# A change to a kernel

A Trainium2 kernel in raw Bass. Each change is traced through the code before it is run; then its result is given, and at the end why.

## The inputs

From the reference program:

~~~python
kernel_name = 'mk_cond_resid_d1_seqx_r2_c37050'
_drawn_inputs = setup_inputs
def setup_inputs(seed: int=0):
    np.random.seed(seed)
    _w = jnp.asarray
    def _rec_inputs():
        import jax
        import jax.numpy as jnp
        _rk = jax.random.key(seed)
        x = 7.22e-05 + 1 * jax.random.normal(jax.random.fold_in(_rk, 1), (8, 512, 1024), jnp.float32)
        _lenS = 512 - jax.random.randint(jax.random.fold_in(_rk, 7), (8,), 0, max(1, 512 // 4) + 1, jnp.int32)
        _lenS2 = 512 - jax.random.randint(jax.random.fold_in(_rk, 8), (8,), 0, max(1, 512 // 4) + 1, jnp.int32)
        cond_2048 = jax.random.bernoulli(jax.random.fold_in(_rk, 11), 0.5063, (8, 1024)).astype(jnp.float32)
        return (x, cond_2048)
    x, cond_2048 = _rec_inputs()
    def _L0_cond_setup():
        import jax, jax.numpy as jnp
        import numpy as np
        NH = 8
        NEG = -1e+30
        key = jax.random.key(seed)
        k1, k2, k3, k4 = jax.random.split(key, 4)
        B, D, T = (4, 512, 1024)
        x = jax.random.normal(k1, (B, D, T), dtype=jnp.float32)
        mask = jax.random.randint(k2, (B, T), 0, 2).astype(jnp.float32)
        lim = float(np.sqrt(6.0 / (D + D)))
        Wq = jax.random.uniform(k3, (D, D), dtype=jnp.float32, minval=-lim, maxval=lim)
        Wo = jax.random.uniform(k4, (D, D), dtype=jnp.float32, minval=-lim, maxval=lim)
        return {'x': x, 'mask': mask, 'Wq': Wq, 'Wo': Wo}
    _L0_cond_all = _L0_cond_setup()
    _L0_cond_in = {k: v for k, v in _L0_cond_all.items() if k in ('Wq', 'Wo')}
    del _L0_cond_all
    return {'x': x, 'cond_2048': cond_2048, 'L0_cond_Wq': _L0_cond_in['Wq'], 'L0_cond_Wo': _L0_cond_in['Wo']}
def setup_inputs(seed=0):
    import zlib
    import numpy as np
    out = dict(_drawn_inputs(seed))
    spreads = {}
    factors = {}
    for name, (base, spread) in spreads.items():
        noise = np.random.default_rng([zlib.crc32(name.encode()), seed]).standard_normal(out[name].shape)
        drawn = base * np.exp(spread * noise) if base else spread * noise
        out[name] = jnp.asarray(drawn.astype(out[name].dtype))
    for name, factor in factors.items():
        out[name] = (out[name] * factor).astype(out[name].dtype)
    return out
~~~

## The kernel

This version passes the check below. Parts that the changes do not touch are left out, as marked.

~~~python
from contextlib import ExitStack
import concourse.bass as bass
from concourse import mybir
F32 = mybir.dt.float32
F32R = mybir.dt.float32r
F16 = mybir.dt.float16
I32 = mybir.dt.int32
ALU = mybir.AluOpType
ACT = mybir.ActivationFunctionType
AX = mybir.AxisListType
P = 128
NB, D, T, NH, DK = 8, 512, 1024, 8, 64
NT = T // P
NC = D // P
NP = NH // 2
# ... lines 16 to 19 left out
SEMS = ["wq", "wo", "mask", "iota", "consts", "counts", "prefix", "ready", "chain",
        "ones", "wq_hi", "wo_hi", "w_lo", "idx",
        "xsum", "xbar_mm", "mh", "ml", "qb_mm", "qb", "qh", "ql", "const", "constd", "xadd",
        "xt_mm", "xh", "xl", "q_mm", "km", "off", "pad", "tq", "th", "z", "tl", "tv_mm", "v",
        "mx_mm", "mx", "mxp", "tb_mm", "nm", "s_mm", "exp", "acc", "pv", "den_mm",
        "den", "num", "rd", "ctx", "sel", "ctx_hi", "ctx_lo", "y_mm", "y", "xm0", "xm1"]
# ... lines 26 to 28 left out
class Eng:
# ... lines 30 to 32 left out
    def wait_ge(self, sem, value):
        if value > self.met.get(sem.name, 0):
            self.e.wait_ge(sem, value)
            self.met[sem.name] = value
class Plan:
    def __init__(self, nc, sb, stack, tag, width, narrow):
        W = self.W = width
        KT = self.KT = -(-W // P)
        KW = self.KW = KT * P
        self.narrow = narrow
        self.rows = [min(P, W - kt * P) for kt in range(KT)]
        self.keys = self.rows[:-1] + [65] if narrow else self.rows
# ... lines 45 to 47 left out
        self.U = 2 * KT
        self.nM = 4 if narrow else 2
        self.nP = 5 if narrow else 4
        self.nV = 3 if narrow else 1
        self.nQ = 2 if narrow else 4
# ... lines 53 to 59 stand in the diff
        self.P4 = [t(f"Plast{i}", [P, W], F32) for i in range(2 if narrow else 0)]
        self.rd = t("rd", [P, W], F32)
        self.cf = t("cf", [P, W], F32)
        self.acc = [t(f"acc{i}", [P, W], F32) for i in range(self.nS)]
        self.xh = t("xh", [P, NC, WX], F32R)
        self.xl = t("xl", [P, NC, WX], F32R)
        if narrow:
            self.ch = t("ctx_h", [P, NP, KW], F32R)
            self.cl = t("ctx_l", [P, NP, KW], F32R)
            self.mh, self.ml = self.xh[:, :, W:WX], self.xl[:, :, W:WX]
        else:
            self.ch, self.cl = self.xh, self.xl
            self.mh = t("xbar_h", [P, NC, 4], F32R)[:, :, :]
            self.ml = t("xbar_l", [P, NC, 4], F32R)[:, :, :]
        self.qb = t("qbar", [P, 2, NP, 4], F32)
        self.V = [t(f"V{i}", [P, KT, P], F32) for i in range(self.nV)]
        self.xs = [t(f"xs{i}", [P, D], F32) for i in range(self.nX)]
        self.xm = [t(f"xm{i}", [P, D], F32) for i in range(2)]
        self.xsum = t("xsum", [P, D], F32)
        self.const = t("const", [P, D], F32) if narrow else None
        self.km = t("km", [P, WX], F32)
# ... lines 81 to 87 left out
        self.mx = t("mx", [P, 2, 2 * NT], F32)
        self.off = t("off", [1, W], F32)
    def slot(self, b, kt):
        if not self.narrow:
            return kt
        return (b % 2) * 5 + kt if kt < 5 else 5 + kt
# ... lines 94 to 97 left out
    def p(self, g, kt, e):
        if self.narrow:
            return self.P4[e] if kt == self.KT - 1 else self.Pb[(8 * g + 2 * kt + e) % self.nP]
        return self.Pb[self.unit(g, kt, e) % self.nP]
    def p_before(self, g, kt, e):
        if self.narrow and kt == self.KT - 1:
            return g - 1, kt, e
        n = 8 if self.narrow else self.U
        g0, k = divmod(n * g + 2 * kt + e - self.nP, n)
        return g0, k // 2, k % 2
    def added(self, g, kt, e):
        return 2 * (self.KT - 1) * g + 2 * (kt - 1) + e + 1
# ... lines 110 to 113 left out
    def plane(self, i, n, lo, hi, rows):
        return self.M[i][rows, n * self.W + lo:n * self.W + hi]
# ... lines 116 to 123 left out
def attention_kernel(nc: bass.Bass, xt: bass.AP, maskp: bass.AP, wqt: bass.AP, wot: bass.AP,
                     wqn: bass.AP, out: bass.AP, narrow: int = NARROW):
    with ExitStack() as ctx:
        def sb(name, shape, dt, stack=ctx):
            return stack.enter_context(nc.sbuf_tensor(name, shape, dt))
        S = {n: ctx.enter_context(nc.semaphore("s_" + n)) for n in SEMS}
        G0 = ctx.enter_context(nc.psum_tensor("G0", [P, 1024], F32))
        G1 = ctx.enter_context(nc.psum_tensor("G1", [P, 1024], F32))
# ... lines 132 to 167 left out
        with ExitStack() as st:
            pn = Plan(nc, sb, st, "n", narrow, True)
        with ExitStack() as st:
            pw = Plan(nc, sb, st, "w", T, False)
# ... lines 172 to 190 left out
        def pe_prepare(e):
# ... lines 192 to 194 left out
            e.matmul(G1[:, 0:64], ones16[:, :], m16[:, :], start=True, stop=True).then_inc(S["prefix"])
        def dve_prepare(e):
# ... lines 197 to 209 left out
            tot = G1[:, 0:64].rearrange("p (b t) -> p b t", b=NB)
# ... lines 211 to 242 left out
        class Pe:
            def __init__(self, e, c):
                self.e, self.w, self.c = e, Eng(e), c
                self.bank = [None, None]
# ... lines 247 to 262 stand in the diff
                self.take(1)
                for k in range(NC):
                    ins = e.matmul(G1[:, 512 + 4 * k:516 + 4 * k], c.xsum[:, k * P:(k + 1) * P], ones[:, 0:4],
                                   start=True, stop=True)
                ins.then_inc(S["xbar_mm"])
                self.bank[1] = (S["ml"], b + 1)
            def q(self, g, f):
                e, w, c = self.e, self.w, self.c
                b, p = divmod(g, NP)
                w.wait_ge(S["xl"], c.KT * (b + 1))
                w.wait_ge(S["ml"], b + 1)
                w.wait_ge(S["w_lo"], 1)
                self.take(f)
                n = 0
                for k in range(NC):
                    for xx, ww in ((c.xh, wq_h), (c.xl, wq_h), (c.xh, wq_l)):
                        ins = e.matmul(G1[:, 512 * f:512 * f + c.HQ], ww[:, k, p * P:(p + 1) * P],
                                       xx[:, k, f * c.HQ:(f + 1) * c.HQ], start=n == 0, stop=n == 11)
                        n += 1
                self.bank[f] = (S["tq"], g + 1)
                if f:
                    ins.then_inc(S["q_mm"])
            def qbar(self, b):
                e, w, c = self.e, self.w, self.c
                w.wait_ge(S["ml"], b + 1)
                w.wait_ge(S["w_lo"], 1)
                self.take(0)
                for p in range(NP):
                    n = 0
                    for k in range(NC):
                        for xx, ww in ((c.mh, wq_h), (c.ml, wq_h), (c.mh, wq_l)):
                            ins = e.matmul(G1[:, 4 * p:4 * p + 4], ww[:, k, p * P:(p + 1) * P], xx[:, k, :],
# ... lines 295 to 297 left out
                self.bank[0] = (S["qb"], b + 1)
            def tv(self, g):
                e, w, c = self.e, self.w, self.c
                w.wait_ge(S["tq"], g + 1)
                self.take(0)
                self.take(1)
                for kt in range(c.KT):
                    ins = e.transpose(G1[0:c.keys[kt], kt * P:(kt + 1) * P],
                                      c.Tq[g % c.nQ][:, kt * P:kt * P + c.keys[kt]], ident[:, :])
                ins.then_inc(S["tv_mm"])
                self.bank = [(S["v"], g + 1)] * 2
            def mx(self, g, kt, h):
                e, w, c = self.e, self.w, self.c
                z, R = c.Z[h], c.rows[kt]
                u = c.unit(g, kt, h)
                w.wait_ge(S["ones"], 1)
                w.wait_ge(S["z"], 2 * g + h + 1)
                w.wait_ge(S["mx"], u)
                w.wait_ge(S["nm"], g)
                for f in range(2):
                    ins = e.matmul(G0[0:R, 512 * f:512 * f + c.HW], z[:, kt * P:kt * P + R],
                                   z[:, f * c.HW:(f + 1) * c.HW], start=True, stop=True)
                ins.then_inc(S["mx_mm"])
            def tb(self, g):
                e, w, c = self.e, self.w, self.c
                w.wait_ge(S["mxp"] if c.narrow else S["mx"], g + 1 if c.narrow else c.U * (g + 1))
                e.transpose(G0[0:c.U, 0:P], c.mx[:, g % 2, 0:c.U], ident[:, :]).then_inc(S["tb_mm"])
            def s(self, g, kt, h):
                e, w, c = self.e, self.w, self.c
                i, R, t = c.buf(g, h), c.rows[kt], c.unit(g, kt, h)
# ... lines 328 to 331 left out
                k0, k1 = kt * P, kt * P + R
                for f in range(2):
                    q0, q1 = f * c.HW, (f + 1) * c.HW
                    e.matmul(E[0:R, 512 * f:512 * f + c.HW], c.plane(i, 1, k0, k1, slice(0, DK + 2)),
                             c.plane(i, 2, q0, q1, slice(0, DK + 2)), start=True, stop=False)
                    ins = e.matmul(E[0:R, 512 * f:512 * f + c.HW], c.A[i][:, k0:k1],
                                   c.plane(i, 0, q0, q1, slice(0, P)), start=False, stop=True)
                ins.then_inc(S["s_mm"])
            def pv(self, g, kt):
                e, w, c = self.e, self.w, self.c
                R = c.keys[kt]
                w.wait_ge(S["exp"], c.unit(g, kt, 1) + 1)
                w.wait_ge(S["v"], g + 1)
                if R == 65:
                    w.wait_ge(S["pad"], 2 * (g // NP + 1))
                if kt == 0 and g:
                    w.wait_ge(S["num"], g)
                for f in range(2):
                    for h in range(2):
                        ins = e.matmul(O[DK * h:DK * (h + 1), 512 * f:512 * f + c.HW],
                                       c.V[g % c.nV][0:R, kt, DK * h:DK * (h + 1)],
                                       c.p(g, kt, h)[0:R, f * c.HW:(f + 1) * c.HW],
                                       start=kt == 0, stop=kt == c.KT - 1)
                ins.then_inc(S["pv"])
            def den(self, g):
                e, w, c = self.e, self.w, self.c
                w.wait_ge(S["acc"], c.added(g, c.KT - 1, 1))
                self.take(0)
                self.take(1)
                for f in range(2):
                    for h in range(2):
                        ins = e.matmul(G1[DK * h:DK * (h + 1), 512 * f:512 * f + c.HW], ones[:, 0:DK],
                                       c.acc[(2 * g + h) % c.nS][:, f * c.HW:(f + 1) * c.HW], start=True, stop=True)
                ins.then_inc(S["den_mm"])
# ... lines 366 to 372 stand in the diff
                    w.wait_ge(S["ql"], b + 1)
                self.take(i)
                m = 0
                for p in range(NP):
                    for cc, ww in ((c.ch, wo_h), (c.cl, wo_h), (c.ch, wo_l)):
                        ins = e.matmul(G1[:, 512 * i:512 * i + D], cc[:, p, kt * P:(kt + 1) * P], ww[:, p, :],
                                       start=m == 0, stop=m == 11)
                        m += 1
                ins.then_inc(S["y_mm"])
                self.bank[i] = (S["y"], c.KT * b + n + 1)
        class Act:
            def __init__(self, e, c):
                self.e, self.w, self.c = e, Eng(e), c
            def weights(self):
                e, w = self.e, self.w
                w.wait_ge(S["wq"], 16)
# ... lines 389 to 398 stand in the diff
                        w.wait_ge(S["y_mm"], c.KT * b)
                part = G1[:, 512 * i:512 * i + D].rearrange("p (c n) -> p c n", c=NC)[:, :, 0:R]
                e.activation(c.xh[:, :, kt * P:kt * P + R], part, ACT.Copy).then_inc(S["xh"])
            def mean(self, b):
                e, w, c = self.e, self.w, self.c
                w.wait_ge(S["xbar_mm"], b + 1)
                if b:
                    w.wait_ge(S["q_mm"], NP * b)
                    if not c.narrow:
                        w.wait_ge(S["qb_mm"], b)
                e.activation(c.mh, G1[:, 512:528].rearrange("p (k n) -> p k n", k=NC), ACT.Copy,
                             scale=1.0 / T).then_inc(S["mh"])
            def qbar(self, b):
# ... lines 412 to 415 left out
                e.activation(c.qb[:, b % 2, :, :], G1[:, 0:16].rearrange("p (k n) -> p k n", k=NP),
                             ACT.Copy).then_inc(S["qb"])
            def qh(self, b):
                e, w, c = self.e, self.w, self.c
                w.wait_ge(S["qb"], NP * (b + 1))
                if b:
                    w.wait_ge(S["y_mm"], c.KT * (b - 1) + 1)
                e.activation(c.ch[:, :, c.W:c.KW], c.qb[:, b % 2, :, 0:1].to_broadcast([P, NP, c.KW - c.W]),
                             ACT.Copy).then_inc(S["qh"])
            def const(self, b):
                e, w, c = self.e, self.w, self.c
                w.wait_ge(S["y_mm"], c.KT * b + 1)
                if b:
                    w.wait_ge(S["constd"], 16 * b)
                    w.wait_ge(S["xadd"], len(c.last) * b)
                e.activation(c.const[DK:P, :], G1[DK:P, 0:D], ACT.Copy).then_inc(S["const"])
            def th(self, g):
                e, w, c = self.e, self.w, self.c
                w.wait_ge(S["tq"], g + 1)
                if g:
                    w.wait_ge(S["tl"], g)
                    for h in range(2):
                        i = c.buf(g - 1, h)
                        w.wait_ge(S[f"m{i}"], 48 * c.fills(g - 1))
                        w.wait_ge(S[f"a{i}"], 32 * c.fills(g - 1))
                e.activation(c.Th[:, :], c.Tq[g % c.nQ][:, 0:c.W], ACT.Copy).then_inc(S["th"])
            def z(self, g, h):
# ... lines 443 to 446 left out
                part = slice(DK * h, DK * h + DK)
                e.activation(c.Z[h][part, :], c.Tq[g % c.nQ][part, 0:c.W], ACT.Copy).then_inc(S["z"])
            def v(self, g):
                e, w, c = self.e, self.w, self.c
                v, full = c.V[g % c.nV], c.W // P
                w.wait_ge(S["tv_mm"], g + 1)
                if g >= c.nV:
                    w.wait_ge(S["pv"], c.KT * (g - c.nV + 1))
                ins = e.activation(v[:, 0:full, :], G1[:, 0:full * P].rearrange("p (t n) -> p t n", n=P), ACT.Copy)
                if full < c.KT:
                    ins = e.activation(v[0:c.keys[full], full, :], G1[0:c.keys[full], full * P:c.KW], ACT.Copy)
                ins.then_inc(S["v"])
            def nm(self, g):
# ... lines 460 to 464 left out
                e.activation(c.nm[g % 2][:, :], G0[0:c.U, 0:P], ACT.Copy, scale=-1.0).then_inc(S["nm"])
            def exp(self, g, kt, h):
                e, w, c = self.e, self.w, self.c
                t, R = c.unit(g, kt, h), c.rows[kt]
                g0, k0, h0 = c.p_before(g, kt, h)
                if g0 >= 0:
                    w.wait_ge(S["pv"], c.KT * g0 + k0 + 1)
# ... lines 472 to 475 left out
                e.activation(c.halves_sb(c.p(g, kt, h))[0:R], c.halves(E)[0:R], ACT.Exp, scale=SCALE).then_inc(S["exp"])
            def den(self, g):
# ... lines 478 to 483 left out
                e.activation(c.halves_sb(c.rd), c.halves(G1), ACT.Copy).then_inc(S["den"])
            def num(self, g):
                e, w, c = self.e, self.w, self.c
                w.wait_ge(S["pv"], c.KT * (g + 1))
                if g:
                    w.wait_ge(S["ctx_lo"], g)
                e.activation(c.halves_sb(c.cf), c.halves(O), ACT.Copy).then_inc(S["num"])
            def ctx(self, g):
                e, w, c = self.e, self.w, self.c
                b, p = divmod(g, NP)
# ... lines 494 to 497 left out
                if c.narrow and b:
                    w.wait_ge(S["y_mm"], c.KT * b)
                if not c.narrow:
                    w.wait_ge(S["q_mm"], NP * (b + 1))
                e.activation(c.ch[:, p, 0:c.W], c.cf[:, :], ACT.Copy).then_inc(S["ctx_hi"])
        class Dve:
            def __init__(self, e, c):
                self.e, self.w, self.c = e, Eng(e), c
            def begin(self):
                e, c = self.e, self.c
                for i in range(c.nM):
                    e.memset(c.M[i][DK:DK + 2, c.W:2 * c.W + c.KW].bitcast(F32), 1.0)
                e.memset(c.Z[0][DK:P, :].bitcast(F32), 0.0)
                e.memset(c.Z[1][0:DK, :].bitcast(F32), 0.0)
                if c.narrow:
                    e.memset(c.km[:, c.W:], 1.0)
                e.memset(c.mx[:, :, :], 0.0).then_inc(S["ones"])
            def weights(self):
                e, w = self.e, self.w
                w.wait_ge(S["wq_hi"], 1)
                e.tensor_tensor(wq_l[:, :, :], wq_f[:, :, :], wq_h[:, :, :].bitcast(F32),
                                ALU.subtract).then_inc(S["w_lo"])
# ... lines 520 to 529 stand in the diff
            def km(self, b):
                e, c = self.e, self.c
                e.tensor_scalar(c.km[:, 0:c.W], row16[:, 0:c.W], cnt[:, b:b + 1], None, ALU.is_lt).then_inc(S["km"])
            def pad(self, b):
                e, w, c = self.e, self.w, self.c
                for h in range(2):
                    if b:
                        w.wait_ge(S["pv"], c.KT * NP * b)
                        w.wait_ge(S["acc"], c.added(NP * b - 1, c.KT - 1, h))
                    e.tensor_scalar(c.P4[h][DK:DK + 1, :], row16[DK:DK + 1, 0:c.W], cnt[DK:DK + 1, b:b + 1], None,
                                    ALU.is_ge).then_inc(S["pad"])
            def off(self, b):
                e, w, c = self.e, self.w, self.c
                if b:
                    for h in range(2):
                        w.wait_ge(S[f"m{c.buf(NP * b - 1, h)}"], 48 * c.fills(NP * b - 1))
                e.tensor_scalar(c.off[:, :], row16[0:1, 0:c.W], live[:, b:b + 1], NEG, ALU.is_ge,
                                ALU.mult).then_inc(S["off"])
            def tq(self, g):
                e, w, c = self.e, self.w, self.c
                w.wait_ge(S["q_mm"], g + 1)
                w.wait_ge(S["km"], g // NP + 1)
# ... lines 552 to 557 left out
                e.tensor_tensor(c.halves_sb(c.Tq[g % c.nQ]), c.halves_q(G1), c.halves_sb(c.km),
                                ALU.mult).then_inc(S["tq"])
            def qb(self, g):
                e, w, c = self.e, self.w, self.c
                b, p = divmod(g, NP)
# ... lines 563 to 581 left out
            def mx(self, g, kt, h):
                e, w, c = self.e, self.w, self.c
                u, R = c.unit(g, kt, h), c.rows[kt]
                w.wait_ge(S["mx_mm"], u + 1)
                w.wait_ge(S["ones"], 1)
                if g >= 2 and u % c.U == 0:
                    w.wait_ge(S["tb_mm"], g - 1)
                k = h * c.KT + kt
                e.reduce_max(c.mx[0:R, g % 2, k:k + 1], c.halves(G0)[0:R], AX.XY).then_inc(S["mx"])
            def mxp(self, g):
                e, w, c = self.e, self.w, self.c
                w.wait_ge(S["mx"], c.U * (g + 1))
                m = c.mx[:, g % 2, 0:c.U].rearrange("p (h k) -> p h k", h=2)
                e.scalar_tensor_tensor(out=m, in0=drop[:, g // NP, None, 0:c.KT].to_broadcast([P, 2, c.KT]), scalar=-NEG,
                                       in1=m, op0=ALU.mult, op1=ALU.add).then_inc(S["mxp"])
            def rd(self, g, i):
                e, w, c = self.e, self.w, self.c
                n = c.W // 4
                w.wait_ge(S["den"], g + 1)
                e.reciprocal(c.rd[:, i * n:(i + 1) * n], c.rd[:, i * n:(i + 1) * n]).then_inc(S["rd"])
            def ctx(self, g):
                e, w, c = self.e, self.w, self.c
                w.wait_ge(S["rd"], 4 * (g + 1))
                w.wait_ge(S["num"], g + 1)
                e.tensor_tensor(c.cf[:, :], c.cf[:, :], c.rd[:, :], ALU.mult).then_inc(S["ctx"])
# ... lines 607 to 612 left out
            def sel(self, g):
                e, w, c = self.e, self.w, self.c
                b, p = divmod(g, NP)
                w.wait_ge(S["ctx"], g + 1)
                w.wait_ge(S["qb"], b + 1)
                e.tensor_tensor(c.cf[:, :], c.cf[:, :], c.km[:, :], ALU.mult).then_inc(S["sel"])
                e.tensor_scalar(c.rd[:, :], c.km[:, :], -1.0, 1.0, ALU.mult, ALU.add).then_inc(S["sel"])
                w.wait_ge(S["sel"], 3 * g + 2)
                e.scalar_tensor_tensor(out=c.cf[:, :], in0=c.rd[:, :], scalar=c.qb[:, b % 2, p, 0:1], in1=c.cf[:, :],
                                       op0=ALU.mult, op1=ALU.add).then_inc(S["sel"])
            def mean(self, b, i):
                e, w, c = self.e, self.w, self.c
                for k in (0, 1) if i == 1 else (i,):
                    w.wait_ge(S[f"xm{k % 2}"], 16 * (4 * b + k // 2 + 1))
                if i == 1 and b:
                    w.wait_ge(S["xbar_mm"], b)
                if i > 1:
                    w.wait_ge(S["xsum"], 7 * b + i - 1)
                before = c.xm[0] if i == 1 else c.xsum
                e.tensor_tensor(c.xsum[:, :], before[:, :], c.xm[i % 2][:, :], ALU.add).then_inc(S["xsum"])
            def ml(self, b):
                e, w, c = self.e, self.w, self.c
                w.wait_ge(S["mh"], b + 1)
                e.scalar_tensor_tensor(out=c.ml, in0=G1[:, 512:528].rearrange("p (k n) -> p k n", k=NC),
                                       scalar=1.0 / T, in1=c.mh.bitcast(F32), op0=ALU.mult,
# ... lines 638 to 644 stand in the diff
                    w.wait_ge(S["const"], b + 1)
                    w.wait_ge(S[f"x{c.slot(b, kt)}"], 16 * c.use(b, kt))
                e.tensor_tensor(x[:, :], G1[:, 512 * i:512 * i + D], x[:, :], ALU.add).then_inc(S["y"])
            def xadd(self, b, kt):
                e, w, c = self.e, self.w, self.c
                x = c.xs[c.slot(b, kt)]
                w.wait_ge(S["const"], b + 1)
                w.wait_ge(S["constd"], 16 * (b + 1))
                w.wait_ge(S[f"x{c.slot(b, kt)}"], 16 * c.use(b, kt))
                e.tensor_tensor(x[:, :], x[:, :], c.const[:, :], ALU.add).then_inc(S["xadd"])
        class Pool:
# ... lines 656 to 661 left out
            def gather(self, b, kt):
                e, w, c = self.e, self.w, self.c
                s, n = c.slot(b, kt), c.use(b, kt)
                w.wait_ge(S["idx"], 16 * (b + 1))
                if n > 1:
                    w.wait_ge(S[f"o{s}"], 16 * (n - 1))
                e.indirect_dma_start(
                    out=c.xs[s][:, :], out_offset=None, in_=xt,
                    in_offset=bass.IndirectOffsetOnAxis(ap=idx[:, b, kt:kt + 1], axis=0)).then_inc(S[f"x{s}"], 16)
            def store(self, b, kt):
# ... lines 672 to 678 stand in the diff
                    out=out, out_offset=bass.IndirectOffsetOnAxis(ap=idx[:, b, kt:kt + 1], axis=0),
                    in_=c.xs[s][:, :], in_offset=None).then_inc(S[f"o{s}"], 16)
            def acc(self, g, kt, h):
                e, w, c = self.e, self.w, self.c
                t, R, a = c.unit(g, kt, h), c.keys[kt], c.acc[(2 * g + h) % c.nS]
                w.wait_ge(S["exp"], t + 1)
                if R == 65:
                    w.wait_ge(S["pad"], 2 * (g // NP) + h + 1)
# ... lines 687 to 693 left out
                e.tensor_tensor(a[0:R, :], c.p(g, kt, h)[0:R, :], before[0:R, :], ALU.add).then_inc(S["acc"])
            def end(self):
                c = self.c
                for b in (NB - 2, NB - 1):
                    for kt in range(NT):
                        self.w.wait_ge(S[f"o{c.slot(b, kt)}"], 16 * c.use(b, kt))
        class Sp:
# ... lines 701 to 706 left out
            def mean(self, b, i):
                e, w, c = self.e, self.w, self.c
                if i > 1 or b:
                    w.wait_ge(S["xsum"], 7 * b + max(1, i - 2) if i > 1 else 7 * b)
                e.dma_start(c.xm[i % 2][:, :], xt[b * T + i * P:b * T + (i + 1) * P, :]).then_inc(S[f"xm{i % 2}"], 16)
            def const(self, b):
                e, w, c = self.e, self.w, self.c
                w.wait_ge(S["const"], b + 1)
                e.dma_start(c.const[0:DK, :], c.const[DK:P, :]).then_inc(S["constd"], 16)
            def load(self, g, h):
                e, w, c = self.e, self.w, self.c
                i = c.buf(g, h)
                src = slice(DK * h, DK * h + DK)
# ... lines 720 to 723 left out
                if g0 >= 0:
                    w.wait_ge(S["s_mm"], c.unit(g0, c.KT - 1, h) + 1)
                e.dma_start(c.planes(i, slice(0, DK)).bitcast(F32),
                            hi[:, None, :].to_broadcast([DK, 3, c.W])).then_inc(S[f"m{i}"], 16)
                e.dma_start(c.A[i][DK:P, :].bitcast(F32), hi).then_inc(S[f"a{i}"], 16)
                w.wait_ge(S["tl"], g + 1)
                e.dma_start(c.plane(i, 0, 0, c.W, slice(DK, P)).bitcast(F32), lo).then_inc(S[f"m{i}"], 16)
                e.dma_start(c.A[i][0:DK, :].bitcast(F32), lo).then_inc(S[f"a{i}"], 16)
                w.wait_ge(S["off"], g // NP + 1)
                e.dma_start(c.plane(i, 1, 0, c.W, slice(DK + 1, DK + 2)).bitcast(F32),
                            c.off[:, :]).then_inc(S[f"m{i}"], 16)
            def nm(self, g, h):
                e, w, c = self.e, self.w, self.c
                i = c.buf(g, h)
                w.wait_ge(S["nm"], g + 1)
                w.wait_ge(S["ones"], 1)
                if g >= c.nM // 2:
                    w.wait_ge(S["s_mm"], c.unit(g - c.nM // 2, c.KT - 1, h) + 1)
# ... lines 742 to 748 stand in the diff
        def batch(b):
# ... lines 750 to 757 stand in the diff
            u = Pe(e, pn)
            u.mean(0)
            for g in STEPS:
                b, p = divmod(g, NP)
                for j in range(10):
                    of = g + 2 if j >= 8 else g + 1
                    if here(g):
                        u.s(g, j // 2, j % 2)
                    if here(g) and j >= 3 and j % 2:
# ... lines 767 to 791 stand in the diff
            u = Act(e, pn)
            u.weights()
# ... lines 794 to 811 stand in the diff
                    if here(g):
# ... lines 813 to 819 stand in the diff
                        u.ctx(g - 1)
                    if p == 2 and batch(b) and j == 9:
                        u.qh(b)
        def dve_narrow(e):
            u = Dve(e, pn)
            u.begin()
            u.weights()
            for i in range(1, NT):
                u.mean(0, i)
            u.km(0)
            u.off(0)
            for g in STEPS:
# ... lines 832 to 886 stand in the diff
                u.gather(0, kt)
            for g in STEPS:
                b, p = divmod(g, NP)
# ... lines 890 to 903 stand in the diff
                        u.order(b + 2, j)
            u.end()
        def sp_narrow(e):
            u = Sp(e, pn)
            u.mean(0, 0)
            u.mean(0, 1)
            u.idx(0)
            for i in range(2, NT):
                u.mean(0, i)
            u.idx(1)
            for i in range(2):
                u.mean(1, i)
            for g in STEPS:
                b, p = divmod(g, NP)
                if p == 1 and batch(b - 1):
                    u.const(b - 1)
                if p == 0 and b > 0 and batch(b + 1):
                    u.idx(b + 1)
                for h in range(2):
                    if here(g + 1):
                        u.nm(g + 1, h)
                for h in range(2):
                    if here(g + 2):
                        u.load(g + 2, h)
                if p == 1 and b >= 0 and batch(b + 2):
                    u.mean(b + 2, 0)
                    u.mean(b + 2, 1)
                if p == 2 and batch(b + 2):
                    u.mean(b + 2, 2)
                    u.mean(b + 2, 3)
                if p == 3 and batch(b + 2):
                    u.mean(b + 2, 4)
                    u.mean(b + 2, 5)
                if p == 0 and b >= 0 and batch(b + 1):
                    u.mean(b + 1, 6)
                    u.mean(b + 1, 7)
        def pe_wide(e):
            u = Pe(e, pw)
            for b in range(NB):
                u.mean(b)
# ... lines 944 to 949 left out
                for g in range(NP * b, NP * b + NP):
                    u.tv(g)
                    for k in range(pw.U):
                        u.mx(g, k // 2, k % 2)
# ... lines 954 to 961 left out
        def act_wide(e):
            u = Act(e, pw)
            u.weights()
            for b in range(NB):
                u.mean(b)
# ... lines 967 to 981 left out
        def dve_wide(e):
            u = Dve(e, pw)
            u.begin()
            u.weights()
            for b in range(NB):
                for i in range(1, NT):
                    u.mean(b, i)
                u.ml(b)
                for kt in range(NT):
                    u.x(b, kt)
                u.km(b)
                u.off(b)
                for g in range(NP * b, NP * b + NP):
                    u.tq(g)
                for g in range(NP * b, NP * b + NP):
                    u.tl(g)
                    for k in range(pw.U):
                        u.mx(g, k // 2, k % 2)
                    for i in range(4):
                        u.rd(g, i)
# ... lines 1002 to 1006 left out
        def pool_wide(e):
            u = Pool(e, pw)
            for b in range(NB):
                for tt in range(NT):
                    u.order(b, tt)
                for kt in range(NT):
                    u.gather(b, kt)
                for g in range(NP * b, NP * b + NP):
                    for kt in range(1, NT):
# ... lines 1016 to 1022 stand in the diff
            for b in range(NB):
                u.idx(b)
                for i in range(NT):
                    u.mean(b, i)
# ... lines 1027 to 1100 left out
~~~

## The check

Each version is built for the chip and then run in the instruction-level simulator with its race detector on. The run must end, and the outputs must be finite and agree with the reference within bounds. A version can fail by a data race, a semaphore race, a deadlock, NaN or inf, wrong values, a read of memory that it has not written, or a refusal by the build. The simulator fills memory that was never written with NaN and refuses most reads of bytes that still belong to an earlier tile. The race detector takes semaphore waits and drains, with what follows from them, as order. Queue order serves between TensorE's matmuls and transposes, except in the row-tile case below; on another engine it does not order a compute instruction's write after an earlier compute instruction's read, whatever the distance. It also counts as data races, when nothing orders them, two engines on one PSUM bank and 32-partition quadrant, reads included; two matmuls from different row tiles of one tiling mode into one bank and quadrant; and two Pool instructions in which different Q7 cores both read or both write the same 16 partitions, the cores being counted from each operand's start partition. A wait on an engine's compute instruction covers its earlier compute instructions. Most reads of SBUF or PSUM bytes last written under another tensor's name are refused, padding included.

## Change 1, to the kernel above

~~~diff
--- before.py
+++ after.py
@@ -53,7 +53,7 @@
         self.nS = 4 if narrow else 2
         self.nX = 13 if narrow else 8
         self.last = range(KT, NT)
-        self.y_order = [KT - 1] + list(range(KT - 1))
+        self.tiles = [KT - 1] + list(range(KT - 1))
         def t(name, shape, dt):
             return sb(f"{tag}_{name}", shape, dt, stack)
         self.Pb = [t(f"P{i}", [P, W], F32) for i in range(self.nP)]
@@ -247,16 +247,17 @@
             def take(self, i):
                 if self.bank[i] is not None:
                     self.w.wait_ge(*self.bank[i])
-            def x(self, b, kt):
-                e, w, c = self.e, self.w, self.c
-                s, R, i = c.slot(b, kt), c.rows[kt], kt % 2
+            def x(self, b, n):
+                e, w, c = self.e, self.w, self.c
+                kt, i = c.tiles[n], n % 2
+                s, R = c.slot(b, kt), c.rows[kt]
                 w.wait_ge(S[f"x{s}"], 16 * c.use(b, kt))
                 self.take(i)
                 for k in range(NC):
                     ins = e.transpose(G1[:, 512 * i + k * P:512 * i + k * P + R], c.xs[s][0:R, k * P:(k + 1) * P],
                                       ident[0:R, 0:R])
                 ins.then_inc(S["xt_mm"])
-                self.bank[i] = (S["xl"], c.KT * b + kt + 1)
+                self.bank[i] = (S["xl"], c.KT * b + n + 1)
             def mean(self, b):
                 e, w, c = self.e, self.w, self.c
                 w.wait_ge(S["xsum"], 7 * (b + 1))
@@ -366,7 +367,7 @@
                 self.bank = [(S["den"], g + 1)] * 2
             def y(self, b, n):
                 e, w, c = self.e, self.w, self.c
-                kt, i = c.y_order[n], n % 2
+                kt, i = c.tiles[n], n % 2
                 w.wait_ge(S["ctx_lo"], NP * (b + 1))
                 w.wait_ge(S["w_lo"], 2)
                 if c.narrow:
@@ -389,10 +390,11 @@
                 e.activation(wq_h[:, :, :], wq_f[:, :, :], ACT.Copy).then_inc(S["wq_hi"])
                 w.wait_ge(S["wo"], 16)
                 e.activation(wo_h[:, :, :], wo_f[:, :, :], ACT.Copy).then_inc(S["wo_hi"])
-            def x(self, b, kt):
-                e, w, c = self.e, self.w, self.c
-                R, i = c.rows[kt], kt % 2
-                w.wait_ge(S["xt_mm"], c.KT * b + kt + 1)
+            def x(self, b, n):
+                e, w, c = self.e, self.w, self.c
+                kt, i = c.tiles[n], n % 2
+                R = c.rows[kt]
+                w.wait_ge(S["xt_mm"], c.KT * b + n + 1)
                 if b:
                     w.wait_ge(S["q_mm"], NP * b)
                     if not c.narrow:
@@ -520,10 +522,11 @@
                 w.wait_ge(S["wo_hi"], 1)
                 e.tensor_tensor(wo_l[:, :, :], wo_f[:, :, :], wo_h[:, :, :].bitcast(F32),
                                 ALU.subtract).then_inc(S["w_lo"])
-            def x(self, b, kt):
-                e, w, c = self.e, self.w, self.c
-                R, i = c.rows[kt], kt % 2
-                w.wait_ge(S["xh"], c.KT * b + kt + 1)
+            def x(self, b, n):
+                e, w, c = self.e, self.w, self.c
+                kt, i = c.tiles[n], n % 2
+                R = c.rows[kt]
+                w.wait_ge(S["xh"], c.KT * b + n + 1)
                 part = G1[:, 512 * i:512 * i + D].rearrange("p (c n) -> p c n", c=NC)[:, :, 0:R]
                 e.tensor_tensor(c.xl[:, :, kt * P:kt * P + R], part, c.xh[:, :, kt * P:kt * P + R].bitcast(F32),
                                 ALU.subtract).then_inc(S["xl"])
@@ -638,7 +641,7 @@
                                        op1=ALU.subtract).then_inc(S["ml"])
             def y(self, b, n):
                 e, w, c = self.e, self.w, self.c
-                kt, i = c.y_order[n], n % 2
+                kt, i = c.tiles[n], n % 2
                 x = c.xs[c.slot(b, kt)]
                 w.wait_ge(S["y_mm"], c.KT * b + n + 1)
                 if n == 0 and c.narrow:
@@ -672,7 +675,7 @@
                 e, w, c = self.e, self.w, self.c
                 s = c.slot(b, kt)
                 if kt < c.KT:
-                    w.wait_ge(S["y"], c.KT * b + c.y_order.index(kt) + 1)
+                    w.wait_ge(S["y"], c.KT * b + c.tiles.index(kt) + 1)
                 else:
                     w.wait_ge(S["xadd"], len(c.last) * b + kt - c.KT + 1)
                 e.indirect_dma_start(
@@ -742,7 +745,6 @@
                 e.dma_start(c.plane(i, 2, 0, c.KW, slice(DK, DK + 1)).bitcast(F32),
                             c.nm[g % 2][h * c.KT:(h + 1) * c.KT, :].bitcast(F32)).then_inc(S[f"nmd{i}"], 16)
         MX = [(2,), (3,), (4,), (5,), (6, 7), (8,), (9,), (), (0,), (1,)]
-        XT = [(0, 1), (2,), (3,), (4,), (), (), (), (), (), ()]
         STEPS = range(-2, NG + 3)
         def here(g):
             return 0 <= g < NG
@@ -750,8 +752,14 @@
             return 0 <= b < NB
         def y_unit(g, j):
             b, p = divmod(g, NP)
-            n = j - 8 if p == 0 else j + 2 if p == 1 else -1
-            return (b - 1, n) if batch(b - 1) and 0 <= n < 5 else None
+            n = {9: 0}.get(j, -1) if p == 0 else {0: 1, 1: 2, 3: 3, 5: 4}.get(j, -1) if p == 1 else -1
+            return (b - 1, n) if batch(b - 1) and n >= 0 else None
+        def x_units(g, j):
+            b, p = divmod(g, NP)
+            of = {8: (0,), 9: (1,)}.get(j, ()) if p == 1 else {0: (2, 3), 1: (4,)}.get(j, ()) if p == 2 else ()
+            if g == -2:
+                of = {0: (0, 1), 1: (2, 3), 2: (4,)}.get(j, ())
+            return [(b + 1, n) for n in of if batch(b + 1) and g >= -2]
         def ago(g, j):
             return (g, j - 1) if j else (g - 1, 9)
         def pe_narrow(e):
@@ -767,25 +775,24 @@
                         u.pv(g, (j - 3) // 2)
                     if here(g - 1) and j == 1:
                         u.pv(g - 1, 4)
+                    if here(g + 2) and j == 8:
+                        u.tv(g + 2)
                     for k in MX[j][:1]:
                         if here(of):
                             u.mx(of, k // 2, k % 2)
                     if here(g + 1) and j == 7:
                         u.tb(g + 1)
-                    if p == 2 and batch(b + 1):
-                        for kt in XT[j]:
-                            u.x(b + 1, kt)
-                    if y_unit(g, j):
-                        u.y(*y_unit(g, j))
-                    if here(g - 1) and j == 3:
+                    if here(g - 1) and j == 2:
                         u.den(g - 1)
-                    if here(g + 2) and j in (4, 5):
-                        u.q(g + 2, j - 4)
+                    if here(g + 2) and j in (4, 6):
+                        u.q(g + 2, j // 2 - 2)
                     for k in MX[j][1:]:
                         if here(of):
                             u.mx(of, k // 2, k % 2)
-                    if here(g + 2) and j == 7:
-                        u.tv(g + 2)
+                    if y_unit(g, j):
+                        u.y(*y_unit(g, j))
+                    for x in x_units(g, j):
+                        u.x(*x)
                     if p == 1 and b >= 0 and batch(b + 1) and j == 9:
                         u.mean(b + 1)
         def act_narrow(e):
@@ -794,18 +801,17 @@
             for g in STEPS:
                 b, p = divmod(g, NP)
                 for j in range(10):
-                    if p == 2 and batch(b + 1):
-                        if j == 0:
-                            u.mean(b + 1)
-                        for kt in XT[j - 1]:
-                            u.x(b + 1, kt)
-                    if here(g - 1) and j == 4:
+                    for x in x_units(*ago(g, j)):
+                        u.x(*x)
+                    if p == 2 and batch(b + 1) and j == 0:
+                        u.mean(b + 1)
+                    if here(g - 1) and j == 3:
                         u.den(g - 1)
                     if here(g + 1) and j == 8:
                         u.nm(g + 1)
-                    if here(g + 2) and j == 7:
+                    if here(g + 2) and j == 8:
                         u.z(g + 2, 1)
-                    if here(g + 2) and j == 8:
+                    if here(g + 2) and j == 9:
                         u.v(g + 2)
                     if y_unit(*ago(g, j)) == (b - 1, 0):
                         u.const(b - 1)
@@ -813,7 +819,7 @@
                         u.exp(g, j // 2, j % 2)
                     if here(g - 1) and j == 2:
                         u.num(g - 1)
-                    if here(g + 2) and j == 6:
+                    if here(g + 2) and j == 7:
                         u.z(g + 2, 0)
                         u.th(g + 2)
                     if here(g - 1) and j == 6:
@@ -832,55 +838,57 @@
                 b, p = divmod(g, NP)
                 for j in range(10):
                     of = g + 2 if j >= 8 else g + 1
-                    if here(g + 2) and j == 6:
+                    if here(g + 2) and j == 7:
                         u.tq(g + 2)
-                    if here(g + 2) and j == 7:
+                    if here(g + 2) and j == 8:
                         u.tl(g + 2)
                         u.qb(g + 2)
                     if y_unit(*ago(g, j)):
                         u.y(*y_unit(*ago(g, j)))
-                    if p == 2 and batch(b + 1):
-                        if j == 0:
-                            u.ml(b + 1)
-                        for kt in XT[j - 1]:
-                            u.x(b + 1, kt)
-                    for k in MX[j]:
+                    if p == 2 and batch(b + 1) and j == 0:
+                        u.ml(b + 1)
+                    for x in x_units(*ago(g, j)):
+                        u.x(*x)
+                    if here(g - 1) and j == 5:
+                        u.rd(g - 1, 2)
+                    for k in MX[j][:1]:
+                        if here(of):
+                            u.mx(of, k // 2, k % 2)
+                    if here(g - 1) and j in (3, 4, 5):
+                        u.rd(g - 1, (0, 1, 3)[j - 3])
+                    for k in MX[j][1:]:
                         if here(of):
                             u.mx(of, k // 2, k % 2)
                     if here(g + 1) and j == 6:
                         u.mxp(g + 1)
-                    if p == 0 and batch(b) and j == 3:
-                        u.pad(b)
-                    if p == 2 and b >= 0 and batch(b + 1) and j == 4:
-                        u.km(b + 1)
-                        u.off(b + 1)
-                    if here(g - 1) and j in (4, 5):
-                        u.rd(g - 1, 2 * (j - 4))
-                        u.rd(g - 1, 2 * (j - 4) + 1)
                     if here(g - 1) and j == 6:
                         u.ctx(g - 1)
                     if here(g - 1) and j == 7:
                         u.ctx_lo(g - 1)
+                    if p == 0 and batch(b) and j == 2:
+                        u.pad(b)
+                    if p == 2 and b >= 0 and batch(b + 1) and j == 6:
+                        u.km(b + 1)
+                    if p == 2 and b >= 0 and batch(b + 1) and j == 8:
+                        u.off(b + 1)
                     if p == 3 and batch(b) and j == 0:
                         u.ql(b)
-                    if p == 2 and batch(b + 2) and j == 8:
+                    if p == 2 and batch(b + 2) and j == 9:
                         u.mean(b + 2, 1)
-                    if p == 3 and batch(b + 2) and j in (2, 8):
-                        u.mean(b + 2, 2 + (j == 8))
-                    if p == 0 and b >= 0 and batch(b + 1) and j in (2, 7):
-                        u.mean(b + 1, 4 + (j == 7))
-                    if p == 1 and b >= 0 and batch(b + 1) and j in (7, 8):
-                        u.mean(b + 1, 6 + (j == 8))
-                    if p == 1 and batch(b - 1) and j in (6, 9):
-                        u.xadd(b - 1, 5 + (j == 9))
-                    if p == 2 and batch(b - 1) and j == 1:
-                        u.xadd(b - 1, 7)
+                    if p == 3 and batch(b + 2) and j in (1, 9):
+                        u.mean(b + 2, 2 + (j == 9))
+                    if p == 0 and b >= 0 and batch(b + 1) and j in (1, 8):
+                        u.mean(b + 1, 4 + (j == 8))
+                    if p == 1 and b >= 0 and batch(b + 1) and j in (1, 3):
+                        u.mean(b + 1, 6 + (j == 3))
+                    if p == 1 and batch(b - 1) and j in (7, 8, 9):
+                        u.xadd(b - 1, j - 2)
         def pool_narrow(e):
             u = Pool(e, pn)
             for tt in range(NT):
                 u.order(0, tt)
-            for kt in range(5):
-                u.gather(0, kt)
+            for n in range(5):
+                u.gather(0, pn.tiles[n])
             for tt in range(NT):
                 u.order(1, tt)
             for kt in range(5, NT):
@@ -890,14 +898,14 @@
                 for j in range(10):
                     if here(g) and j >= 2:
                         u.acc(g, j // 2, j % 2)
-                    if p == 1 and batch(b - 1) and 1 <= j <= 5:
-                        u.store(b - 1, pn.y_order[j - 1])
-                    if p == 1 and b >= 0 and batch(b + 1) and j >= 5:
-                        u.gather(b + 1, j - 5)
-                    if p == 1 and batch(b - 1) and j in (7, 9):
-                        u.store(b - 1, 5 + (j == 9))
-                    if p == 2 and batch(b - 1) and j == 2:
-                        u.store(b - 1, 7)
+                    if p == 1 and batch(b - 1) and j in (1, 2, 3, 5, 7):
+                        u.store(b - 1, pn.tiles[(1, 2, 3, 5, 7).index(j)])
+                    if p == 1 and b >= 0 and batch(b + 1) and j in (4, 5, 6, 8, 9):
+                        u.gather(b + 1, pn.tiles[(4, 5, 6, 8, 9).index(j)])
+                    if p == 1 and batch(b - 1) and j == 9:
+                        u.store(b - 1, 5)
+                    if p == 2 and batch(b - 1) and j in (0, 2):
+                        u.store(b - 1, 6 + j // 2)
                     if p == 2 and 0 < b < NB and j >= 7:
                         u.gather(b, j - 2)
                     if p == 3 and b >= 0 and batch(b + 2) and j <= 7:
@@ -1016,7 +1024,7 @@
                         u.acc(g, kt, 0)
                         u.acc(g, kt, 1)
                 for n in range(NT):
-                    u.store(b, pw.y_order[n])
+                    u.store(b, pw.tiles[n])
             u.end()
         def sp_wide(e):
             u = Sp(e, pw)
~~~

### Trace

1. The hunks, in order.
 - Plan: `y_order` becomes `tiles`, which is [4,0,1,2,3] narrow (KT=5) and [7,0..6] wide.
 - Pe.x, Act.x, Dve.x: the index is now a position n. The tile is `c.tiles[n]` and the G1 bank is n%2. Counts on `xt_mm`, `xh` and `xl` go by n.
 - Pe.y, Dve.y, store: rename only.
 - `XT` is removed. `y_unit` is respaced and `x_units` is added.
 - pe_narrow: tv moves from j=7 to j=8, den from 3 to 2, q half 1 from 5 to 6. y and x now come at the end of j.
 - act_narrow: den at 3, z at 7 and 8, th at 7, v at 9. x is called from `x_units(*ago(g, j))` at the top of j.
 - dve_narrow: tq at 7; tl and qb at 8; rd spread over 3 to 5; pad, km, off, mean and xadd moved.
 - pool_narrow: gathers follow `tiles`; stores and gathers are respaced. pool_wide: rename.

2. Index change. Can the engines disagree about tile or bank? All three use `kt, i = c.tiles[n], n % 2`. Narrow n=0 gives tile 4 and bank 0 on each. PE increments `xt_mm` to 5b+1, ACT waits for `c.KT * b + n + 1`, DVE waits for `xh` at the same number. Destination columns still go by kt, so every tile lands in its own place. In the wide plan the printed Pool loop gathers 0..7, and Pe.x waits for the slot's own `x{s}`; n=0 needs tile 7 first, whose gather has no wait on a transpose in the printed lines. The wide callers of Pe.x and Act.x are in omitted lines.

3. Prologue, g=-2 (b=-1, p=2). ACT and DVE at j=0 ask for x_units(-3,9), which `g >= -2` empties. They then do mean(0) and ml(0). PE has issued mean(0) (bank[1]=(ml,1)), then at j=0 x(0,0) in bank 0 and x(0,1), which waits for ml at 1. ACT and DVE serve n=0,1 at j=1, n=2,3 at j=2, n=4 at j=3. PE n=2 waits for xl at 1 and n=3 for xl at 2, both supplied by work already ahead in those queues. q(0,0) at j=4 needs xl at 5, q(0,1) at j=6 gives q_mm=1, tq(0) follows at DVE j=7, and tv(0) at PE j=8. This part advances.

4. Z and v in the prologue. PE mx(0,0,0) at j=8 needs `z` at 1; ACT gives it at j=7. mx(0,0,1) at j=9 needs z at 2; ACT gives it at j=8. v(0) on ACT at j=9 waits for `tv_mm` at 1, which PE issued at j=8. No x unit intervenes at g=-2, j=8, so v(0) is reached. g=-1 and g=0 have p=3 and p=0, for which `x_units` is empty; v(1) and v(2) pass the same way.

5. g=1 (b=0, p=1): the new place for transposes of batch 1. `{8: (0,), 9: (1,)}` gives x(1,0) at j=8 and x(1,1) at j=9. PE order at j=8:
 - tv(3), which ends with `self.bank = [(S["v"], g + 1)] * 2`, here (v,4);
 - mx(3,0,0);
 - x(1,0), bank 0, whose `self.take(i)` emits a wait for v at 4.
 Had PE waited for v at 4 earlier? Nothing printed on PE before this waits for that value: v(3) follows tv(3), so it cannot have been met. The wait is real.

6. Who raises v to 4? Only Act.v does, and v(3) is called in act_narrow at g=1 under `if here(g + 2) and j == 9`. What stands in front of it in the ACT queue? At the top of the same j=9, `for x in x_units(*ago(g, j))` asks for (1,8), which is [(1,0)]. So Act.x(1,0) is issued before v(3). It waits for `xt_mm` at 5·1+0+1 = 6.

7. Can xt_mm reach 6 otherwise? Batch 0 gave five increments. The sixth belongs to Pe.x(1,0), which stands behind the wait for v at 4. Thus ACT x(1,0) waits for PE x(1,0), PE x(1,0) waits for v(3), and v(3) stands behind ACT x(1,0) in the in-order ACT stream. The cycle closes irrespective of timing. The old code had the transposes at p=2, j=0..3, after v at j=8 of the preceding step, so this cycle is new.

8. A second place: y. At p=1, j=5 the unit is n=4, bank 0. For g=5, PE at j=4 issued q(7,0), which sets bank[0]=(tq,8). Pe.y(0,4) at j=5 then takes bank 0 and waits for tq at 8. Dve.tq(7) waits for q_mm at 8, which `if f:` gives only in q(7,1) at PE j=6, behind y. That is another cycle, later than the first. y units n=0 (g=4, j=9) and n=1,2,3 (g=5, j=0,1,3) precede q and do not have it.

9. Remaining pieces, briefly. den(g-1) at PE j=2 and ACT j=3 comes before q half 0 at j=4, which waits for den; that is consistent. rd pieces 0, 1, 2, 3 at j=3, 4, 5, 5 total four increments before ctx at j=6. DVE mean(1,6) and (1,7) at g=1, j=1 and 3 raise xsum to 14 before PE mean(1) at j=9. Pool gathers tile 4 of batch 1 at g=1, j=4, ahead of PE j=8. None of these releases the cycle of step 7.

10. Is the narrow body the one that runs? The branch lines are omitted. The mask has probability 0.5063 over 1024, near 518 live positions with a spread of about 16; KT=5 with 65 keys in the last tile points to a width of 576, so the narrow body is expected.

11. Weighing. The cycle at g=1 between PE x(1,0), ACT x(1,0) and ACT v(3) is certain on every schedule and precedes the y cycle at g=5. No race or unwritten read was found ahead of it. The forecast is a hang.

Verdict before the run: it deadlocks (chance of passing: 3 in 100).

### Result

The version deadlocked.

~~~text
DeadlockException: Deadlock detected!
simulate(): machine quiescent with 49 timeline(s) still parked — deadlock:
  core 0 I-14173: parked on SemWait { wait: SyncWait { sync_type: semaphore, id: 125, ant_name: Some("s_xt_mm"), wait_mode: sem_ge_imm, wait_value: Some(6), wait_reg: None }, receive_overhead_ns: 4 }
  core 0 I-18709: parked on SemWait { wait: SyncWait { sync_type: semaphore, id: 126, ant_name: Some("s_xh"), wait_mode: sem_ge_imm, wait_value: Some(6), wait_reg: None }, receive_overhead_ns: 7 }
  core 0 I-23005: parked on SemWait { wait: SyncWait { sync_type: semaphore, id: 144, ant_name: Some("s_exp"), wait_mode: sem_ge_imm, wait_value: Some(20), wait_reg: None }, receive_overhead_ns: 8 }
[cut]
~~~

## Trying a fix

Steps 5 to 7 found it: `s_xt_mm` 6 parks ACT's x(1,0), `s_xh` 6 DVE's, `s_exp` 20 Pool's acc(1,4,1); PE's line is cut. v must precede x. Step 8's y needs an earlier slot; DVE's ml(1), queued before x(1,1), blocks PE's mean(1) likewise.

~~~diff
--- before.py
+++ after.py
@@ -753,5 +753,5 @@
         def y_unit(g, j):
             b, p = divmod(g, NP)
-            n = {9: 0}.get(j, -1) if p == 0 else {0: 1, 1: 2, 3: 3, 5: 4}.get(j, -1) if p == 1 else -1
+            n = {9: 0}.get(j, -1) if p == 0 else {0: 1, 1: 2, 2: 3, 3: 4}.get(j, -1) if p == 1 else -1
             return (b - 1, n) if batch(b - 1) and n >= 0 else None
         def x_units(g, j):
@@ -802,4 +802,6 @@
                 b, p = divmod(g, NP)
                 for j in range(10):
+                    if here(g + 2) and j == 9:
+                        u.v(g + 2)
                     for x in x_units(*ago(g, j)):
                         u.x(*x)
@@ -812,6 +814,4 @@
                     if here(g + 2) and j == 8:
                         u.z(g + 2, 1)
-                    if here(g + 2) and j == 9:
-                        u.v(g + 2)
                     if y_unit(*ago(g, j)) == (b - 1, 0):
                         u.const(b - 1)
@@ -846,8 +846,8 @@
                     if y_unit(*ago(g, j)):
                         u.y(*y_unit(*ago(g, j)))
+                    for x in x_units(*ago(g, j)):
+                        u.x(*x)
                     if p == 2 and batch(b + 1) and j == 0:
                         u.ml(b + 1)
-                    for x in x_units(*ago(g, j)):
-                        u.x(*x)
                     if here(g - 1) and j == 5:
                         u.rd(g - 1, 2)
~~~

v(3) now frees both banks before ACT asks for x(1,0). DVE's x(1,1) raises `xl` to 7, so PE's mean(1) can run before `ml` waits for it. At g=5, y units 3 and 4 follow den in PE order and precede q half 0, which waits for `y` at 5, served at DVE j=4. Semaphore totals and bank parity stay as they were. The remaining risk is a wait or hazard in the left-out lines; a pass is likely. Chance of passing: 85 in 100.

The patched version passed the check.

The pass confirms that with all three mends the schedule ends with correct values in the simulator; the patched version was not run on a chip. It cures the fault by queue order and adds no wait. It gives up the change's wider spacing of y units 3 and 4. Starting `x_units` at j=9 would also put `v` ahead of x on ACT. No hunk was tested alone, and the first try reads `s_exp` through the left-out `unit`.

## Why change 1 failed

The deciding rule comes from the code: a wait cannot be met by an increment queued behind a wait that depends on it. Before the change, PE issued x at p=2, after v's place in ACT's queue, y at p=1 ended at j=2, ahead of q half 0, and PE's mean of the next batch preceded that batch's transposes. A chip would hang too, since each engine runs its own instruction stream.

The trace in hindsight. The forecast was right, with the right cause, which steps 5 to 7 decided. The message confirms that the narrow body runs, which step 10, with the branch lines left out, had inferred from the mask's probability and the 65 keys of the last tile. Step 8's y cycle recounts correctly; no run reached it, and it is absent from the patched version. Step 9 checked `xsum` at 14 for PE mean(1) but did not examine its `take(1)`, so the third cycle, through `ml` and `xl` at 7, was missed; the patched version lacks it too.

To carry over. When work that takes a shared PSUM bank moves, earlier or later, in a hand-written per-engine schedule, look up, for it and for the bank's next user, the semaphore that the user before left for `take`. Follow its increment back through the queues: nothing that the increment needs, by its own waits or by those queued in front of it, may stand behind that `take`.
